# A change to a kernel

A Trainium2 kernel in raw Bass. Each change is traced through the code before it is run; then its result is given, and at the end why.

## The inputs

From the reference program:

~~~python
kernel_name = 'mk_gnn_preln_d4_gnn_r32_6f862b'
~~~

The reference program's inputs, by name, type and shape:

~~~text
x: float32 [3125, 256]
src: int32 [50000]
dst: int32 [50000]
edge_type_2: int32 [50000]
edge_type_8: int32 [50000]
L0_gnn_Wp1: float32 [256, 256]
L0_gnn_bp1: float32 [256]
L0_gnn_Wm1: float32 [256, 512]
L0_gnn_bm1: float32 [256]
L0_gnn_Wm2: float32 [256, 512]
L0_gnn_bm2: float32 [256]
L0_gnn_Wm3: float32 [256, 512]
L0_gnn_bm3: float32 [256]
L0_gnn_ln2_g: float32 [256]
L0_gnn_ln2_b: float32 [256]
L0_gnn_ln3_g: float32 [256]
L0_gnn_ln3_b: float32 [256]
L1_gnn_w_in: float32 [256, 256]
L1_gnn_b_in: float32 [256]
L1_gnn_wq: float32 [3, 256, 256]
L1_gnn_wk: float32 [3, 256, 256]
L1_gnn_wv: float32 [3, 256, 256]
L1_gnn_wp: float32 [3, 256, 256]
L1_gnn_bp: float32 [3, 256]
L2_gnn_W_rel: float32 [2, 256, 256]
L2_gnn_b_rel: float32 [2, 256]
L2_gnn_W_ih: float32 [1024, 256]
L2_gnn_b_ih: float32 [1024]
L2_gnn_b_hh: float32 [1024]
L2_gnn_W1: float32 [128, 256]
L2_gnn_b1: float32 [128]
L2_gnn_W2: float32 [128, 128]
L2_gnn_b2: float32 [128]
L2_gnn_W3: float32 [256, 128]
L2_gnn_b3: float32 [256]
L3_gnn_weight: float32 [8, 256, 256]
L3_gnn_sl_w: float32 [256, 256]
L3_gnn_sl_b: float32 [256]
~~~

## The kernel

This version passes the check below. Parts that the changes do not touch are left out, as marked.

~~~python
from contextlib import ExitStack
import concourse.bass as bass
from concourse import mybir
F32 = mybir.dt.float32
BF16 = mybir.dt.bfloat16
I32 = mybir.dt.int32
ALU = mybir.AluOpType
ACT = mybir.ActivationFunctionType
AX_X = mybir.AxisListType.X
P = 128
N = 3125
E = 50000
D = 256
K2 = D // P
TILES = -(-E // P)
BLOCKS = -(-N // P)
NODES = BLOCKS * P
RING = 8
UNROLL = 2 * RING
STEPS = -(-(TILES + BLOCKS - 1) // UNROLL) * UNROLL
SPAD = 512
CHUNKS = SPAD // P
assert TILES <= SPAD and STEPS <= SPAD
NCOL = 400
NGROUP = NODES // NCOL
TRS = 5
ROW = D + 1
EPS = 1e-5
RESET = -2e38
LOW = -1e30
SM_EPS = 1e-9
LAYERS = 3
FAR = 1e6
FUNCS = {"Relu": ACT.Relu, "Copy": ACT.Copy, "Sqrt": ACT.Sqrt, "Identity": ACT.Identity,
         "Sigmoid": ACT.Sigmoid, "Tanh": ACT.Tanh}
REL2, REL8 = 2, 8
GROUPS = [
# ... lines 38 to 44 left out
BIASES = ["bp1", "bm1", "bm2", "bm3", "ln2_g", "ln2_b", "ln3_g", "ln3_b", "b_in", "bp_0", "bp_1", "bp_2",
# ... lines 46 to 77 left out
def ln(src, centred, squares):
    return [("dense", "mean", [src], "M", "Copy", None), ("centre", src, centred, squares),
            ("dense", "mean", [squares], "M", "Sqrt", None), ("recip",)]
def gnn_kernel(nc, edges, xT, weights, biases, out, table, table_rel, table_typ, spill, resets):
    PLAN = plan()
    FIRST = {kind: [n for n, s in enumerate(PLAN) if s[0] == kind][0] for kind in {s[0] for s in PLAN}}
    with ExitStack() as ctx:
        def sb(name, shape, dt=F32):
            return ctx.enter_context(nc.sbuf_tensor(name, shape, dt))
        def sem(name):
            return ctx.enter_context(nc.semaphore(name))
        X = sb("X", [P, K2, NODES])
        H = sb("H", [P, K2, NODES])
        B = sb("B", [P, K2, NODES])
        C = sb("C", [P, K2, NODES])
        AM = sb("AM", [P, BLOCKS * ROW + NODES])
        A = AM[:, 0:BLOCKS * ROW].rearrange("p (b r) -> p b r", r=ROW)
        M = AM[:, BLOCKS * ROW:].rearrange("p (o n) -> p o n", o=1)
        G = AM[:, 0:BLOCKS * 3 * D // 2].bitcast(BF16).rearrange("p (b s d) -> p b s d", s=3, d=D)
        BIG = {"X": X, "H": H, "B": B, "C": C, "M": M}
        def window(h, c):
            return C[:, c, h * 4 * P:(h + 1) * 4 * P]
        W = sb("W", [P, max(sum(k * m for _, k, m in g) for g in GROUPS)])
        Wfold = sb("Wfold", [P, 2, K2, D])
        bias = sb("bias", [P, len(BIASES), K2])
        ring = sb("ring", [P, RING, ROW])
        work = sb("work", [P, 2 * TRS * D])
        stage_in = work[:, 0:TRS * D].rearrange("p (k d) -> p k d", d=D)
        stage_out = work[:, TRS * D:].rearrange("p (k d) -> p k d", d=D)
        ohot = work[:, 0:RING * P].rearrange("p (k e) -> p k e", e=P)
        ohot_bf = work[:, 0:RING * P // 2].bitcast(BF16).rearrange("p (k e) -> p k e", e=P)
        back = work[:, 1024:1536].rearrange("p (k d) -> p k d", d=D)
        junk = work[:, 1536:1792]
        resetw = work[:, 1792:2304].bitcast(BF16).rearrange("p (h e) -> p h e", h=2)
        ohT = work[:, 2304:2432].bitcast(BF16).rearrange("p (k e) -> p k e", e=P)
        ident = sb("ident", [P, P])
        identb = sb("identb", [P, P], BF16)
        ones = sb("ones", [P, P])
        meanw = sb("meanw", [P, K2, P])
        epsc = sb("epsc", [P, 1])
# ... lines 118 to 133 left out
        sm_a = stage_in[:, 0:2, :].rearrange("p a d -> p (a d)").rearrange("p (c e) -> p c e", e=P)
        sm_b = stage_in[:, 2:4, :].rearrange("p a d -> p (a d)").rearrange("p (c e) -> p c e", e=P)
        sm_c = stage_out[:, 0:2, :].rearrange("p a d -> p (a d)").rearrange("p (c e) -> p c e", e=P)
        PS = ctx.enter_context(nc.psum_tensor("PS", [P, 8, 512], F32))
        PSB = PS[:].rearrange("p b e -> p (b e)").bitcast(BF16).rearrange("p (b e) -> p b e", b=8)
        flatB = B[:].rearrange("p c n -> p (c n)")
        flatC = C[:].rearrange("p c n -> p (c n)")
        flatH = H[:].rearrange("p c n -> p (c n)")
        edge_int = flatB[:, 0:6 * SPAD].bitcast(I32).rearrange("p (a c e) -> p a c e", a=6, e=P)
        scratch = flatB[:, 6 * SPAD:7 * SPAD]
        counts = flatB[:, 7 * SPAD:7 * SPAD + 32]
        small = flatB[:, 7 * SPAD + 32:7 * SPAD + 224].rearrange("p (j b) -> p j b", b=32)
        bound = flatB[:, 7 * SPAD + 224:7 * SPAD + 224 + BLOCKS + 1]
        ge2 = flatB[:, 7 * SPAD + 256:7 * SPAD + 256 + BLOCKS]
# ... lines 148 to 151 left out
        diag = flatH[:, 0:2 * SPAD].rearrange("p (a s) -> p a s", a=2)
        row128 = flatH[:, 2 * SPAD:3 * SPAD]
        pick = flatH[:, 3 * SPAD:7 * SPAD].rearrange("p (c s) -> p c s", c=CHUNKS)
        reset_flat = flatH[:, 7 * SPAD:7 * SPAD + SPAD // 2].bitcast(BF16)
        reset_bf = reset_flat.rearrange("p (c e) -> p c e", e=P)
        def flat_of(rows):
            return (rows if isinstance(rows, bass.AP) else rows[:]).rearrange("p c e -> p (c e)")
        def wide(k):
            base, at = (flatB, k) if k < 3 else (flatC, k - 3)
            return base[:, at * REL8 * D:(at + 1) * REL8 * D]
        wview = {}
        for g in GROUPS:
            at = 0
# ... lines 165 to 170 left out
        def bias_of(name, c):
            return bias[:, BIASES.index(name), c:c + 1]
        stage_done = sem("stage_done")
# ... lines 174 to 190 left out
        slot_free = sem("slot_free")
        spilled = [sem(f"spilled{k}") for k in range(RING)]
        passed = sem("passed")
# ... lines 194 to 198 left out
        oh_made = sem("oh_made")
        oh_tr = sem("oh_tr")
        oht_in = sem("oht_in")
        expanded = sem("expanded")
        summed = sem("summed")
        added = sem("added")
        moved = sem("moved")
        stored = sem("stored")
        block = ctx.enter_context(nc.Block())
        def before(n, kinds):
            return sum(1 for s in PLAN[:n] if s[0] in kinds)
        def groups_before(n):
            return (sum(NGROUP * halves_out(s) for s in PLAN[:n] if s[0] == "dense")
                    + 4 * BLOCKS * before(n, ("table8",)))
        def halves_out(s):
            return 1 if s[1] in ("mean", "W1", "W2") else 2
        TR = ("table", "untranspose", "split")
        TR8 = TR + ("table8",)
        EDGE = ("maxpool", "score", "attend", "sum")
        GATHERS = ("maxpool", "score", "sum")
        SUMS = ("maxpool", "attend", "sum")
        split_step = sem("split_step")
        def pe_hands(n):
            return 4 * before(n, ("steps",)) + before(n, ("fold",)) + 6 * before(n, ("softmax",))
        def dve_hands(n):
            return 4 * before(n, ("steps",)) + 5 * before(n, ("softmax",))
        def one(rows, at):
            return rows[bass.ds(at, 1)].rearrange("o p d -> (o p) d")
        def begin(eng, n):
            if n:
                eng.wait_ge(stage_done, n)
        def block_regs(eng, s, count=4):
            regs = nc.values_load_multi_w_load_instructions(
                blk[0:1, bass.ds(s, count)], engines=(eng.engine,), min_val=0, max_val=BLOCKS - 1,
                skip_runtime_bounds_check_because="the table is cut to the last block")[1]
            return regs
        @block.gpsimd
        def _(pool):
# ... lines 237 to 240 left out
            pool.memset(carry[:], LOW)
            pool.memset(ident[:], 0.0).then_inc(consts, 1)
            pool.iota(iota_row[:], pattern=[[1, P]], base=0, channel_multiplier=0,
                      allow_small_or_imprecise_dtypes=True)
            pool.iota(tail[:], pattern=[[P, CHUNKS]], base=0, channel_multiplier=1,
                      allow_small_or_imprecise_dtypes=True)
            pool.wait_ge(consts, 1)
            pool.affine_select(out=ident[:], in_=ident[:], compare_op=ALU.not_equal, fill=1.0, base=0,
                               pattern=[[-1, P]], channel_multiplier=1).then_inc(consts, 1)
            pool.wait_ge(consts, 2)
            pool.tensor_copy(identb[:], ident[:]).then_inc(consts, 1)
            for n, s in enumerate(PLAN):
                if s[0] not in ("maxpool", "score", "sum"):
                    continue
                begin(pool, n)
                gathers = before(n, ("maxpool", "score", "sum")) * STEPS
                uses = before(n, EDGE) * STEPS
                spills = 1 + before(n, ("score",)) * (STEPS // RING)
                src = {"rel": table_rel, "typ": table_typ}.get(s[-1], table)
                ids = idx[s[-1]] if s[0] == "sum" else idx["src"]
                with pool.Fori(0, STEPS // UNROLL) as i:
                    for h in range(2):
                        pool.wait_ge(slot_free, i * UNROLL + (uses + h * RING + 1))
                        pool.tensor_copy(idx_now[:, h, :], ids[:, bass.ds(i * UNROLL + h * RING, RING)]).then_inc(staged, 1)
                        pool.wait_ge(staged, i * 2 + (gathers // RING + h + 1))
                        for k in range(RING):
                            pool.wait_ge(slot_free, i * UNROLL + (uses + h * RING + k + 1))
                            if s[0] == "score":
                                pool.wait_ge(spilled[k], i * 32 + 16 * (spills + h))
                            pool.sem_inc(passed, 1)
                            pool.indirect_dma_start(
                                ring[:, k, 0:D], None, src,
                                bass.IndirectOffsetOnAxis(ap=idx_now[:, h, k:k + 1], axis=0)).then_inc(gathered[k], 16)
        @block.sync
        def _(sp):
# ... lines 276 to 357 left out
        def _(act):
            for n, s in enumerate(PLAN):
                if s[0] == "dense":
# ... lines 361 to 364 left out
                    with act.Fori(0, NGROUP // 2) as i:
                        for j in range(2 * halves):
# ... lines 367 to 377 left out
                            nc.scalar.activation(dst[:, j % halves, cols], PS[:, bank, 0:NCOL], fn, **more).then_inc(mm_out, 1)
                    act.wait_ge(mm_out, g0 + NGROUP * halves + 4)
                    act.sem_inc(stage_done, 1)
                elif s[0] in TR:
                    begin(act, n)
                    u = before(n, TR8) * BLOCKS
                    with act.Fori(0, BLOCKS // TRS) as i:
                        for k in range(TRS):
                            act.wait_ge(tr_done, i * TRS + (u + k + 1))
                            dst = stage_in[:, k, :]
                            if s[0] == "untranspose":
                                src = A[:, bass.ds(i * TRS + k, 1), 0:D].rearrange("p o d -> p (o d)")
                                if s[1]:
                                    nc.scalar.activation(dst, src, ACT.Copy, scale=rcol[:, bass.ds(i * TRS + k, 1)]).then_inc(tr_in, 1)
                                else:
                                    nc.scalar.activation(dst, src, ACT.Copy).then_inc(tr_in, 1)
                            else:
                                src = BIG[s[1]][:, :, bass.ds(i * (TRS * P) + k * P, P)]
                                nc.scalar.activation(dst.rearrange("p (c e) -> p c e", c=K2), src, ACT.Copy).then_inc(tr_in, 1)
                elif s[0] == "centre":
                    h0 = 2 * before(n, ("centre",))
                    for c in range(K2):
                        act.wait_ge(half_ready, h0 + c + 1)
                        last = nc.scalar.activation(BIG[s[3]][:, c, :], BIG[s[2]][:, c, :], ACT.Square)
                    last.then_inc(stage_done, 1)
                elif s[0] == "tanh":
                    begin(act, n)
                    nc.scalar.activation(BIG[s[1]][:], BIG[s[1]][:], ACT.Tanh).then_inc(stage_done, 1)
                elif s[0] == "table8":
                    g0 = groups_before(n)
                    with act.Fori(0, BLOCKS // TRS) as i:
                        for k in range(TRS):
                            act.wait_ge(tabled[k], i * 16 + 16 * (1 + before(n, ("table",)) * (BLOCKS // TRS)))
                            for q in range(4):
                                act.wait_ge(mm_done, i * (4 * TRS) + (g0 + 4 * k + q + 1))
                                nc.scalar.activation(wide(k)[:, q * 512:(q + 1) * 512], PS[:, (4 * k + q) % 8, :],
                                                     ACT.Copy).then_inc(mm_out, 1)
                elif s[0] == "fold":
                    act.wait_ge(from_pe, pe_hands(n) + 1)
                    for f in range(2):
                        for c in range(K2):
                            last = nc.scalar.activation(Wfold[:, f, c, :], PS[:, 2 * f + c, 0:D], ACT.Copy)
                    last.then_inc(stage_done, 1)
                elif s[0] == "maxpool":
                    m = before(n, ("maxpool",)) * STEPS
                    with act.Fori(0, STEPS // RING) as i:
                        for k in range(RING):
                            act.wait_ge(back_tr, i * RING + (m + k + 1 + 8))
                            act.wait_ge(summed, i * RING + (m + k + 1 - 2 + RING))
                            nc.scalar.activation(back[:, k % 2, :], PS[:, 4 + k % 2, 0:D], ACT.Copy).then_inc(back_in, 1)
                elif s[0] == "score":
                    q = before(n, ("score",)) * STEPS
                    with act.Fori(0, STEPS // RING) as i:
                        for k in range(RING):
                            act.wait_ge(oh_tr, i * RING + (q + k + 1 + RING))
                            act.wait_ge(expanded, i * RING + (q + k + 1))
                            nc.scalar.activation(ohT[:, k % 2, :], PSB[:, k % 2, 0:P], ACT.Copy).then_inc(oht_in, 1)
                elif s[0] == "softmax":
                    act.wait_ge(arg_ready, before(n, ("softmax",)) + 1)
                    nc.scalar.activation(sm_a, sm_c, ACT.Exp).then_inc(exp_done, 1)
        @block.tensor
        def _(pe):
            pe.wait_ge(consts, 3)
            for n, s in enumerate(PLAN):
# ... lines 442 to 535 left out
                elif s[0] == "maxpool":
                    begin(pe, n)
                    u = before(n, EDGE) * STEPS
                    g0 = before(n, GATHERS) * (STEPS // RING)
                    oh0 = before(n, EDGE) * (STEPS // 4)
                    m = before(n, ("maxpool",)) * STEPS
                    a0 = before(n, SUMS) * STEPS
                    def to_features(i, h):
                        pe.wait_ge(win_max, i * 2 + (m // 4 + h + 1))
                        for k4 in range(4):
                            k = 4 * h + k4
                            pe.wait_ge(gathered[k], i * 16 + 16 * (g0 + 1))
                            for c in range(K2):
                                last = nc.tensor.transpose(PS[:, 2 * h + c, k4 * P:(k4 + 1) * P],
                                                           ring[:, k, c * P:(c + 1) * P], ident[:])
                            last.then_inc(slot_free, 1)
                    def to_edges(i, k):
                        pe.wait_ge(back_in, i * RING + (m + k + 1))
                        for c in range(K2):
                            last = nc.tensor.transpose(PS[:, 4 + k % 2, c * P:(c + 1) * P],
                                                       window(k // 4, c)[:, (k % 4) * P:(k % 4 + 1) * P], ident[:])
                        last.then_inc(back_tr, 1)
                    def to_nodes(i, k):
                        pe.wait_ge(back_in, i * RING + (m + k + 1 + 2))
                        pe.wait_ge(added, i * RING + (a0 + k + 1))
                        nc.tensor.matmul(PS[:, 6 + k % 2, 0:D], ohot[:, k, :], back[:, k % 2, :],
                                         start=True, stop=True).then_inc(summed, 1)
                    def body(i, final):
                        for h in range(2):
                            if h == 0:
                                to_features(i, 1)
                            elif not final:
                                to_features(i + 1, 0)
                            pe.wait_ge(win_max, i * 2 + (m // 4 + h + 1 + 2))
                            pe.wait_ge(oh_made, i * 2 + (oh0 + h + 1))
                            to_edges(i, 4 * h)
                            for k in range(4 * h, 4 * h + 4):
                                if k % 4 < 3:
                                    to_edges(i, k + 1)
                                to_nodes(i, k)
# ... lines 576 to 579 left out
                elif s[0] == "score":
# ... lines 581 to 584 left out
                    def turn(i, k):
                        if k % 4 == 0:
                            pe.wait_ge(oh_made, i * 2 + (oh0 + k // 4 + 1))
                        pe.wait_ge(oht_in, i * RING + (q + k + 1))
                        nc.tensor.transpose(PSB[:, k % 2, 0:P], ohot_bf[:, k, :], identb[:]).then_inc(oh_tr, 1)
                    def body(i, final):
                        for k in range(RING):
                            if k % 4 == 0:
                                blocks = block_regs(pe, i * RING + k)
                            if k < RING - 1:
                                turn(i, k + 1)
                            elif not final:
                                turn(i + 1, 0)
                            pe.wait_ge(oht_in, i * RING + (q + k + 1 + 2))
                            pe.wait_ge(slot_free, i * RING + (u + k + 1 + 4))
                            for part in range(3):
                                rows = G[:, bass.ds(blocks[k % 4], 1), part, :].rearrange("p o d -> p (o d)")
                                last = nc.tensor.matmul(PS[:, 2 + k % 4, 0:D], ohT[:, k % 2, :], rhs=rows,
                                                        start=(part == 0), stop=(part == 2))
                            last.then_inc(expanded, 1)
                    turn(0, 0)
                    with pe.Fori(0, STEPS // RING - 1) as i:
                        body(i, False)
                    body(STEPS // RING - 1, True)
                elif s[0] in ("sum", "attend"):
                    begin(pe, n)
                    landed = reloaded if s[0] == "attend" else gathered
                    g0 = before(n, ("attend",) if s[0] == "attend" else GATHERS) * (STEPS // RING)
                    oh0 = before(n, EDGE) * (STEPS // 4)
                    a0 = before(n, SUMS) * STEPS
                    with pe.Fori(0, STEPS // RING) as i:
                        for k in range(RING):
                            if k % 4 == 0:
                                pe.wait_ge(oh_made, i * 2 + (oh0 + k // 4 + 1))
                            pe.wait_ge(landed[k], i * 16 + 16 * (g0 + 1))
                            pe.wait_ge(added, i * RING + (a0 + k + 1 - 4 + 2))
                            nc.tensor.matmul(PS[:, k % 4, 0:ROW], ohot[:, k, :], ring[:, k, :],
                                             start=True, stop=True).then_inc(slot_free, 1)
        @block.vector
        def _(dve):
            done = [0]
            def link(ins):
                done[0] += 1
                ins.then_inc(vec, 1)
                dve.wait_ge(vec, done[0])
            V = nc.vector
            V.memset(ring[:, :, D:ROW], 1.0).then_inc(slot_free, RING)
            V.memset(rcol[:], 0.0).then_inc(mm_out, 4)
            for s_, c_ in ((tr_done, TRS), (tr_out, TRS), (win_max, 2), (back_tr, 8), (back_in, 2), (oh_tr, RING),
                           (oht_in, 2), (expanded, 2), (summed, RING), (added, 2), (moved, 1)):
                dve.sem_inc(s_, c_)
            def one_hots(i, h, loc, scale=None, bf=False):
                if scale is None:
                    to = (ohot_bf if bf else ohot)[:, 4 * h:4 * h + 4, :]
                    at = loc[:, bass.ds(i * RING + 4 * h, 4)].rearrange("p (k o) -> p k o", o=1).to_broadcast([P, 4, P])
                    row = iota_row[:].rearrange("p (o e) -> p o e", o=1).to_broadcast([P, 4, P])
                    V.tensor_tensor(to, row, at, ALU.is_equal).then_inc(oh_made, 1)
                else:
                    for k in range(4 * h, 4 * h + 4):
                        last = V.tensor_scalar(ohot[:, k, :], iota_row[:], loc[:, bass.ds(i * RING + k, 1)],
                                               scale[:, bass.ds(i * RING + k, 1)], ALU.is_equal, ALU.mult)
                    last.then_inc(oh_made, 1)
            for n, s in enumerate(PLAN):
# ... lines 648 to 719 left out
                elif s[0] == "centre":
                    begin(dve, n)
                    for c in range(K2):
                        V.tensor_tensor(BIG[s[2]][:, c, :], BIG[s[1]][:, c, :], M[:, 0, :], ALU.subtract).then_inc(half_ready, 1)
                elif s[0] == "recip":
                    begin(dve, n)
                    V.reciprocal(M[:, 0, :], M[:, 0, :]).then_inc(stage_done, 1)
                elif s[0] == "relu_mul":
                    begin(dve, n)
                    for c in range(K2):
                        last = V.scalar_tensor_tensor(BIG[s[1]][:, c, :], BIG[s[2]][:, c, :], 0.0, M[:, 0, :], ALU.max, ALU.mult)
                    last.then_inc(stage_done, 1)
                elif s[0] == "affine":
                    begin(dve, n)
# ... lines 734 to 736 left out
                    link(last)
                    for c in range(K2):
                        last = V.tensor_scalar(x[:, c, :], x[:, c, :], bias_of(s[3], c), None, ALU.add)
                    last.then_inc(stage_done, 1)
                elif s[0] in ("add", "mul"):
                    begin(dve, n)
                    V.tensor_tensor(BIG[s[1]][:], BIG[s[1]][:], BIG[s[2]][:], ALU.add if s[0] == "add" else ALU.mult)\
                     .then_inc(stage_done, 1)
                elif s[0] == "add_relu":
                    begin(dve, n)
                    link(V.tensor_tensor(BIG[s[1]][:], BIG[s[1]][:], BIG[s[2]][:], ALU.add))
                    V.tensor_scalar(BIG[s[1]][:], BIG[s[1]][:], 0.0, None, ALU.max).then_inc(stage_done, 1)
                elif s[0] in TR:
                    u = before(n, TR8) * BLOCKS
                    v = before(n, TR) * BLOCKS
                    t = before(n, ("table",)) * (BLOCKS // TRS)
                    with dve.Fori(0, BLOCKS // TRS) as i:
                        for k in range(TRS):
# ... lines 755 to 759 left out
                            elif s[0] == "untranspose":
                                V.tensor_copy(BIG[s[2]][:, :, bass.ds(i * (TRS * P) + k * P, P)],
                                              PS[:, k, 0:D].rearrange("p (c e) -> p c e", c=K2)).then_inc(tr_out, 1)
                            else:
                                parts = [G[:, bass.ds(i * TRS + k, 1), a, :].rearrange("p o d -> p (o d)") for a in range(3)]
                                rest = stage_out[:, k, :]
                                b0 = before(n, ("split",)) * 4 * BLOCKS
                                for a in range(2):
                                    V.tensor_copy(parts[a], PS[:, k, 0:D] if a == 0 else rest).then_inc(split_step, 1)
                                    dve.wait_ge(split_step, i * (4 * TRS) + (b0 + 4 * k + 2 * a + 1))
                                    V.tensor_tensor(rest, PS[:, k, 0:D] if a == 0 else rest, parts[a], ALU.subtract)\
# ... lines 771 to 776 left out
                elif s[0] == "table8":
                    begin(dve, n)
                    u = before(n, TR8) * BLOCKS
                    with dve.Fori(0, BLOCKS // TRS) as i:
                        for k in range(TRS):
                            dve.wait_ge(tr_done, i * TRS + (u + k + 1))
                            V.tensor_copy(stage_in[:, k, :].rearrange("p (c e) -> p c e", c=K2),
                                          H[:, :, bass.ds(i * (TRS * P) + k * P, P)]).then_inc(tr_in, 1)
                elif s[0] == "maxpool":
                    begin(dve, n)
                    u = before(n, EDGE) * STEPS
                    m = before(n, ("maxpool",)) * STEPS
                    a0 = before(n, SUMS) * STEPS
                    link(V.memset(A, 0.0))
                    def scans(i, h):
                        dve.wait_ge(win_max, i * 2 + (m // 4 + h + 2))
                        dve.wait_ge(back_tr, i * RING + (m + 4 * h + 4))
                        dve.wait_ge(slot_free, i * RING + (u + 4 * h + 4 + RING))
                        dve.wait_ge(reset_in[h], i * 16 + 16 * (m // RING + 1))
                        for c in range(K2):
                            last = V.tensor_tensor_scan(window(h, c), resetw[:, h, :], PS[:, 2 * h + c, :],
                                                        window(1 - h, c)[:, 4 * P - 1:4 * P], ALU.add, ALU.max)
                        last.then_inc(win_max, 1)
                        one_hots(i, h, eloc)
                    def body(i, final):
                        for h in range(2):
                            if h == 0:
                                scans(i, 1)
                            elif not final:
                                scans(i + 1, 0)
                            blocks = block_regs(dve, i * RING + 4 * h)
                            for k in range(4 * h, 4 * h + 4):
                                dve.wait_ge(summed, i * RING + (m + k + 1 + RING))
                                dve.wait_ge(added, i * RING + (a0 + k + 2))
                                to = A[:, bass.ds(blocks[k % 4], 1), 0:D].rearrange("p o d -> p (o d)")
                                V.tensor_tensor(to, to, PS[:, 6 + k % 2, 0:D], ALU.add).then_inc(added, 1)
                    scans(0, 0)
                    with dve.Fori(0, STEPS // RING - 1) as i:
                        body(i, False)
                    body(STEPS // RING - 1, True)
                    dve.wait_ge(added, a0 + STEPS + 2)
                    dve.sem_inc(stage_done, 1)
                elif s[0] == "score":
# ... lines 820 to 823 left out
                    def body(i, final):
                        dve.wait_ge(moved, i + (q // RING + 1))
                        for h in range(2):
                            for k in range(4 * h, 4 * h + 4):
                                dve.wait_ge(expanded, i * RING + (q + k + 1 + 2))
                                dve.wait_ge(gathered[k], i * 16 + 16 * (g0 + 1))
                                dve.wait_ge(slot_free, i * RING + (u + k + RING))
                                V.tensor_tensor_reduce(junk, PS[:, 2 + k % 4, 0:D], ring[:, k, 0:D], 1.0, 0.0,
                                                       ALU.mult, ALU.add, score8[:, k:k + 1]).then_inc(slot_free, 1)
                            if not final:
                                one_hots(i + 1, h, dloc, bf=True)
                        dve.wait_ge(slot_free, i * RING + (u + RING + RING))
                        V.tensor_copy(score[:, bass.ds(i * RING, RING)], score8[:]).then_inc(moved, 1)
                    for h in range(2):
                        one_hots(0, h, dloc, bf=True)
                    with dve.Fori(0, STEPS // RING - 1) as i:
                        body(i, False)
                    body(STEPS // RING - 1, True)
                elif s[0] in ("sum", "attend"):
                    begin(dve, n)
                    u = before(n, EDGE) * STEPS
                    a0 = before(n, SUMS) * STEPS
                    link(V.memset(A, 0.0))
                    scale = score if s[0] == "attend" else None
                    def body(i, final):
                        for h in range(2):
                            blocks = block_regs(dve, i * RING + 4 * h)
                            for k in range(4 * h, 4 * h + 4):
                                dve.wait_ge(slot_free, i * RING + (u + k + 1 + RING))
                                dve.wait_ge(added, i * RING + (a0 + k + 2))
                                to = A[:, bass.ds(blocks[k % 4], 1), :].rearrange("p o d -> p (o d)")
                                V.tensor_tensor(to, to, PS[:, k % 4, 0:ROW], ALU.add).then_inc(added, 1)
                            if not final:
                                one_hots(i + 1, h, dloc, scale)
                    for h in range(2):
                        one_hots(0, h, dloc, scale)
                    with dve.Fori(0, STEPS // RING - 1) as i:
                        body(i, False)
                    body(STEPS // RING - 1, True)
                    dve.wait_ge(added, a0 + STEPS + 2)
                    total = A[:, :, D:ROW].rearrange("p b o -> p (b o)")
                    if s[0] == "attend":
                        link(V.tensor_scalar(rcol[:], total, SM_EPS, None, ALU.add))
                    else:
                        link(V.tensor_scalar(rcol[:], total, 1.0, None, ALU.max))
                    V.reciprocal(rcol[:], rcol[:]).then_inc(stage_done, 1)
                elif s[0] == "softmax":
                    f0 = pe_hands(n)
# ... lines 872 to 878 left out
                    dve.wait_ge(from_pe, f0 + 2)
                    V.tensor_tensor_scan(carry[0:1, 1:SPAD + 1], rowhas[0:1, 0, :], PS[0:1, 1, :], LOW, ALU.add, ALU.max).then_inc(to_pe, 1)
                    dve.wait_ge(from_pe, f0 + 3)
                    link(V.tensor_copy(carry_col[:], PS[:, 2, 0:CHUNKS]))
# ... lines 883 to 903 left out
def edge_rows(src, dst, type2, type8):
    import numpy as np
    pad = SPAD * P - E
    d = np.concatenate([np.full(1, -1, np.int32), dst, np.full(pad + 1, 9999, np.int32)])
    zero = np.zeros(pad, np.int32)
    rest = [np.concatenate([a, zero]) for a in (src, type2, type8)]
    return np.stack([d[1:-1], d[:-2], d[2:], *rest])
def kernel(**inputs):
# ... lines 912 to 915 left out
    def halves(w):
        return w.reshape(w.shape[0] // P, P, w.shape[1]).transpose(1, 0, 2)
    def group(ws):
        return np.concatenate([halves(w).reshape(P, -1) for w in ws], axis=1)
# ... lines 920 to 943 left out
    def put(name, v):
        arrays[name] = np.ascontiguousarray(v)
        return nc.dram_tensor(name, v.shape, mybir.dt.from_np(v.dtype), kind="ExternalInput").ap()
    e = put("edges", edge_rows(a["src"], a["dst"], a["edge_type_2"], a["edge_type_8"]))
    args = [e, put("xT", xT), [put(f"w{i}", v) for i, v in enumerate(w)], put("bias_in", bias)]
    args.append(nc.dram_tensor("outT", (P, K2, N), F32, kind="ExternalOutput").ap())
    for name, shape, dt in (("table", (NODES, D), F32), ("table_rel", (REL2 * NODES, D), F32),
                            ("table_typ", (REL8 * NODES, D), F32), ("spill", (STEPS, P, D), F32), ("resets", (SPAD, P), BF16)):
        args.append(nc.dram_tensor(name, shape, dt, kind="Internal").ap())
# ... lines 953 to 957 left out
~~~

## The check

Each version is built for the chip and then run in the instruction-level simulator with its race detector on. The run must end, and the outputs must be finite and agree with the reference within bounds. A version can fail by a data race, a semaphore race, a deadlock, NaN or inf, wrong values, a read of memory that it has not written, or a refusal by the build. The simulator fills memory that was never written with NaN and refuses most reads of bytes that still belong to an earlier tile. The race detector takes semaphore waits and drains, with what follows from them, as order. Queue order serves between TensorE's matmuls and transposes, except in the row-tile case below; on another engine it does not order a compute instruction's write after an earlier compute instruction's read, whatever the distance. It also counts as data races, when nothing orders them, two engines on one PSUM bank and 32-partition quadrant, reads included; two matmuls from different row tiles of one tiling mode into one bank and quadrant; and two Pool instructions in which different Q7 cores both read or both write the same 16 partitions, the cores being counted from each operand's start partition. A wait on an engine's compute instruction covers its earlier compute instructions. Most reads of SBUF or PSUM bytes last written under another tensor's name are refused, padding included.

## Change 1, to the kernel above

~~~diff
--- before.py
+++ after.py
@@ -87,11 +87,13 @@
         def sem(name):
             return ctx.enter_context(nc.semaphore(name))
         X = sb("X", [P, K2, NODES])
-        H = sb("H", [P, K2, NODES])
+        HC = sb("HC", [P, 2 * K2 * NODES])
+        H = HC[:, 0:K2 * NODES].rearrange("p (c n) -> p c n", c=K2)
+        C = HC[:, K2 * NODES:].rearrange("p (c n) -> p c n", c=K2)
         B = sb("B", [P, K2, NODES])
-        C = sb("C", [P, K2, NODES])
         AM = sb("AM", [P, BLOCKS * ROW + NODES])
         A = AM[:, 0:BLOCKS * ROW].rearrange("p (b r) -> p b r", r=ROW)
+        A2 = HC[:, 2 * K2 * NODES - BLOCKS * ROW:].rearrange("p (b r) -> p b r", r=ROW)
         M = AM[:, BLOCKS * ROW:].rearrange("p (o n) -> p o n", o=1)
         G = AM[:, 0:BLOCKS * 3 * D // 2].bitcast(BF16).rearrange("p (b s d) -> p b s d", s=3, d=D)
         BIG = {"X": X, "H": H, "B": B, "C": C, "M": M}
@@ -108,6 +110,7 @@
         ohot_bf = work[:, 0:RING * P // 2].bitcast(BF16).rearrange("p (k e) -> p k e", e=P)
         back = work[:, 1024:1536].rearrange("p (k d) -> p k d", d=D)
         junk = work[:, 1536:1792]
+        odd_rows = work[:, 1024:1024 + 2 * ROW].rearrange("p (k r) -> p k r", r=ROW)
         resetw = work[:, 1792:2304].bitcast(BF16).rearrange("p (h e) -> p h e", h=2)
         ohT = work[:, 2304:2432].bitcast(BF16).rearrange("p (k e) -> p k e", e=P)
         ident = sb("ident", [P, P])
@@ -137,8 +140,8 @@
         PS = ctx.enter_context(nc.psum_tensor("PS", [P, 8, 512], F32))
         PSB = PS[:].rearrange("p b e -> p (b e)").bitcast(BF16).rearrange("p (b e) -> p b e", b=8)
         flatB = B[:].rearrange("p c n -> p (c n)")
-        flatC = C[:].rearrange("p c n -> p (c n)")
-        flatH = H[:].rearrange("p c n -> p (c n)")
+        flatC = HC[:, K2 * NODES:]
+        flatH = HC[:, 0:K2 * NODES]
         edge_int = flatB[:, 0:6 * SPAD].bitcast(I32).rearrange("p (a c e) -> p a c e", a=6, e=P)
         scratch = flatB[:, 6 * SPAD:7 * SPAD]
         counts = flatB[:, 7 * SPAD:7 * SPAD + 32]
@@ -155,7 +158,7 @@
         reset_flat = flatH[:, 7 * SPAD:7 * SPAD + SPAD // 2].bitcast(BF16)
         reset_bf = reset_flat.rearrange("p (c e) -> p c e", e=P)
         def flat_of(rows):
-            return (rows if isinstance(rows, bass.AP) else rows[:]).rearrange("p c e -> p (c e)")
+            return rows[:, :, :].rearrange("p c e -> p (c e)")
         def wide(k):
             base, at = (flatB, k) if k < 3 else (flatC, k - 3)
             return base[:, at * REL8 * D:(at + 1) * REL8 * D]
@@ -202,6 +205,10 @@
         expanded = sem("expanded")
         summed = sem("summed")
         added = sem("added")
+        even_added = sem("even_added")
+        odd_out = sem("odd_out")
+        odd_added = sem("odd_added")
+        cleared = sem("cleared")
         moved = sem("moved")
         stored = sem("stored")
         block = ctx.enter_context(nc.Block())
@@ -216,7 +223,6 @@
         TR8 = TR + ("table8",)
         EDGE = ("maxpool", "score", "attend", "sum")
         GATHERS = ("maxpool", "score", "sum")
-        SUMS = ("maxpool", "attend", "sum")
         split_step = sem("split_step")
         def pe_hands(n):
             return 4 * before(n, ("steps",)) + before(n, ("fold",)) + 6 * before(n, ("softmax",))
@@ -227,7 +233,7 @@
         def begin(eng, n):
             if n:
                 eng.wait_ge(stage_done, n)
-        def block_regs(eng, s, count=4):
+        def block_regs(eng, s, count=RING):
             regs = nc.values_load_multi_w_load_instructions(
                 blk[0:1, bass.ds(s, count)], engines=(eng.engine,), min_val=0, max_val=BLOCKS - 1,
                 skip_runtime_bounds_check_because="the table is cut to the last block")[1]
@@ -250,6 +256,19 @@
             pool.wait_ge(consts, 2)
             pool.tensor_copy(identb[:], ident[:]).then_inc(consts, 1)
             for n, s in enumerate(PLAN):
+                if s[0] == "attend":
+                    begin(pool, n)
+                    e0 = before(n, ("attend",)) * (STEPS // 2)
+                    pool.memset(A2, 0.0).then_inc(cleared, 1)
+                    pool.wait_ge(cleared, before(n, ("attend",)) + 1)
+                    with pool.Fori(0, STEPS // RING) as i:
+                        blocks = block_regs(pool, i * RING)
+                        for k in range(1, RING, 2):
+                            pool.wait_ge(odd_out, i * (RING // 2) + (e0 + k // 2 + 1 + 2))
+                            pool.wait_ge(odd_added, i * (RING // 2) + (e0 + k // 2 + 2))
+                            pool.sem_inc(passed, 1)
+                            to = A2[:, bass.ds(blocks[k], 1), :].rearrange("p o d -> p (o d)")
+                            pool.tensor_tensor(to, to, odd_rows[:, k // 2 % 2, :], ALU.add).then_inc(odd_added, 1)
                 if s[0] not in ("maxpool", "score", "sum"):
                     continue
                 begin(pool, n)
@@ -402,7 +421,7 @@
                     last.then_inc(stage_done, 1)
                 elif s[0] == "tanh":
                     begin(act, n)
-                    nc.scalar.activation(BIG[s[1]][:], BIG[s[1]][:], ACT.Tanh).then_inc(stage_done, 1)
+                    nc.scalar.activation(BIG[s[1]][:, :, :], BIG[s[1]][:, :, :], ACT.Tanh).then_inc(stage_done, 1)
                 elif s[0] == "table8":
                     g0 = groups_before(n)
                     with act.Fori(0, BLOCKS // TRS) as i:
@@ -432,6 +451,15 @@
                             act.wait_ge(oh_tr, i * RING + (q + k + 1 + RING))
                             act.wait_ge(expanded, i * RING + (q + k + 1))
                             nc.scalar.activation(ohT[:, k % 2, :], PSB[:, k % 2, 0:P], ACT.Copy).then_inc(oht_in, 1)
+                elif s[0] == "attend":
+                    begin(act, n)
+                    u = before(n, EDGE) * STEPS
+                    e0 = before(n, ("attend",)) * (STEPS // 2)
+                    with act.Fori(0, STEPS // RING) as i:
+                        for k in range(1, RING, 2):
+                            act.wait_ge(slot_free, i * RING + (u + k + 1 + RING))
+                            act.wait_ge(odd_added, i * (RING // 2) + (e0 + k // 2 + 1))
+                            nc.scalar.activation(odd_rows[:, k // 2 % 2, :], PS[:, k % 4, 0:ROW], ACT.Copy).then_inc(odd_out, 1)
                 elif s[0] == "softmax":
                     act.wait_ge(arg_ready, before(n, ("softmax",)) + 1)
                     nc.scalar.activation(sm_a, sm_c, ACT.Exp).then_inc(exp_done, 1)
@@ -539,7 +567,7 @@
                     g0 = before(n, GATHERS) * (STEPS // RING)
                     oh0 = before(n, EDGE) * (STEPS // 4)
                     m = before(n, ("maxpool",)) * STEPS
-                    a0 = before(n, SUMS) * STEPS
+                    a0 = before(n, ("maxpool", "sum")) * STEPS
                     def to_features(i, h):
                         pe.wait_ge(win_max, i * 2 + (m // 4 + h + 1))
                         for k4 in range(4):
@@ -588,9 +616,8 @@
                         pe.wait_ge(oht_in, i * RING + (q + k + 1))
                         nc.tensor.transpose(PSB[:, k % 2, 0:P], ohot_bf[:, k, :], identb[:]).then_inc(oh_tr, 1)
                     def body(i, final):
+                        blocks = block_regs(pe, i * RING)
                         for k in range(RING):
-                            if k % 4 == 0:
-                                blocks = block_regs(pe, i * RING + k)
                             if k < RING - 1:
                                 turn(i, k + 1)
                             elif not final:
@@ -598,7 +625,7 @@
                             pe.wait_ge(oht_in, i * RING + (q + k + 1 + 2))
                             pe.wait_ge(slot_free, i * RING + (u + k + 1 + 4))
                             for part in range(3):
-                                rows = G[:, bass.ds(blocks[k % 4], 1), part, :].rearrange("p o d -> p (o d)")
+                                rows = G[:, bass.ds(blocks[k], 1), part, :].rearrange("p o d -> p (o d)")
                                 last = nc.tensor.matmul(PS[:, 2 + k % 4, 0:D], ohT[:, k % 2, :], rhs=rows,
                                                         start=(part == 0), stop=(part == 2))
                             last.then_inc(expanded, 1)
@@ -608,16 +635,20 @@
                     body(STEPS // RING - 1, True)
                 elif s[0] in ("sum", "attend"):
                     begin(pe, n)
+                    e0 = before(n, ("attend",)) * (STEPS // 2)
                     landed = reloaded if s[0] == "attend" else gathered
                     g0 = before(n, ("attend",) if s[0] == "attend" else GATHERS) * (STEPS // RING)
                     oh0 = before(n, EDGE) * (STEPS // 4)
-                    a0 = before(n, SUMS) * STEPS
+                    a0 = before(n, ("maxpool", "sum")) * STEPS
                     with pe.Fori(0, STEPS // RING) as i:
                         for k in range(RING):
                             if k % 4 == 0:
                                 pe.wait_ge(oh_made, i * 2 + (oh0 + k // 4 + 1))
                             pe.wait_ge(landed[k], i * 16 + 16 * (g0 + 1))
-                            pe.wait_ge(added, i * RING + (a0 + k + 1 - 4 + 2))
+                            if s[0] == "sum":
+                                pe.wait_ge(added, i * RING + (a0 + k + 1 - 4 + 2))
+                            else:
+                                pe.wait_ge(odd_out if k % 2 else even_added, i * (RING // 2) + (e0 + k // 2 + 1))
                             nc.tensor.matmul(PS[:, k % 4, 0:ROW], ohot[:, k, :], ring[:, k, :],
                                              start=True, stop=True).then_inc(slot_free, 1)
         @block.vector
@@ -631,7 +662,8 @@
             V.memset(ring[:, :, D:ROW], 1.0).then_inc(slot_free, RING)
             V.memset(rcol[:], 0.0).then_inc(mm_out, 4)
             for s_, c_ in ((tr_done, TRS), (tr_out, TRS), (win_max, 2), (back_tr, 8), (back_in, 2), (oh_tr, RING),
-                           (oht_in, 2), (expanded, 2), (summed, RING), (added, 2), (moved, 1)):
+                           (oht_in, 2), (expanded, 2), (summed, RING), (added, 2), (moved, 1), (even_added, 2),
+                           (odd_out, 2), (odd_added, 2)):
                 dve.sem_inc(s_, c_)
             def one_hots(i, h, loc, scale=None, bf=False):
                 if scale is None:
@@ -740,12 +772,12 @@
                     last.then_inc(stage_done, 1)
                 elif s[0] in ("add", "mul"):
                     begin(dve, n)
-                    V.tensor_tensor(BIG[s[1]][:], BIG[s[1]][:], BIG[s[2]][:], ALU.add if s[0] == "add" else ALU.mult)\
+                    V.tensor_tensor(BIG[s[1]][:, :, :], BIG[s[1]][:, :, :], BIG[s[2]][:, :, :], ALU.add if s[0] == "add" else ALU.mult)\
                      .then_inc(stage_done, 1)
                 elif s[0] == "add_relu":
                     begin(dve, n)
-                    link(V.tensor_tensor(BIG[s[1]][:], BIG[s[1]][:], BIG[s[2]][:], ALU.add))
-                    V.tensor_scalar(BIG[s[1]][:], BIG[s[1]][:], 0.0, None, ALU.max).then_inc(stage_done, 1)
+                    link(V.tensor_tensor(BIG[s[1]][:, :, :], BIG[s[1]][:, :, :], BIG[s[2]][:, :, :], ALU.add))
+                    V.tensor_scalar(BIG[s[1]][:, :, :], BIG[s[1]][:, :, :], 0.0, None, ALU.max).then_inc(stage_done, 1)
                 elif s[0] in TR:
                     u = before(n, TR8) * BLOCKS
                     v = before(n, TR) * BLOCKS
@@ -786,7 +818,7 @@
                     begin(dve, n)
                     u = before(n, EDGE) * STEPS
                     m = before(n, ("maxpool",)) * STEPS
-                    a0 = before(n, SUMS) * STEPS
+                    a0 = before(n, ("maxpool", "sum")) * STEPS
                     link(V.memset(A, 0.0))
                     def scans(i, h):
                         dve.wait_ge(win_max, i * 2 + (m // 4 + h + 2))
@@ -799,16 +831,16 @@
                         last.then_inc(win_max, 1)
                         one_hots(i, h, eloc)
                     def body(i, final):
+                        blocks = block_regs(dve, i * RING)
                         for h in range(2):
                             if h == 0:
                                 scans(i, 1)
                             elif not final:
                                 scans(i + 1, 0)
-                            blocks = block_regs(dve, i * RING + 4 * h)
                             for k in range(4 * h, 4 * h + 4):
                                 dve.wait_ge(summed, i * RING + (m + k + 1 + RING))
                                 dve.wait_ge(added, i * RING + (a0 + k + 2))
-                                to = A[:, bass.ds(blocks[k % 4], 1), 0:D].rearrange("p o d -> p (o d)")
+                                to = A[:, bass.ds(blocks[k], 1), 0:D].rearrange("p o d -> p (o d)")
                                 V.tensor_tensor(to, to, PS[:, 6 + k % 2, 0:D], ALU.add).then_inc(added, 1)
                     scans(0, 0)
                     with dve.Fori(0, STEPS // RING - 1) as i:
@@ -842,17 +874,24 @@
                 elif s[0] in ("sum", "attend"):
                     begin(dve, n)
                     u = before(n, EDGE) * STEPS
-                    a0 = before(n, SUMS) * STEPS
+                    a0 = before(n, ("maxpool", "sum")) * STEPS
+                    e0 = before(n, ("attend",)) * (STEPS // 2)
                     link(V.memset(A, 0.0))
                     scale = score if s[0] == "attend" else None
                     def body(i, final):
+                        blocks = block_regs(dve, i * RING)
                         for h in range(2):
-                            blocks = block_regs(dve, i * RING + 4 * h)
                             for k in range(4 * h, 4 * h + 4):
+                                if s[0] == "attend" and k % 2:
+                                    continue
                                 dve.wait_ge(slot_free, i * RING + (u + k + 1 + RING))
-                                dve.wait_ge(added, i * RING + (a0 + k + 2))
-                                to = A[:, bass.ds(blocks[k % 4], 1), :].rearrange("p o d -> p (o d)")
-                                V.tensor_tensor(to, to, PS[:, k % 4, 0:ROW], ALU.add).then_inc(added, 1)
+                                to = A[:, bass.ds(blocks[k], 1), :].rearrange("p o d -> p (o d)")
+                                if s[0] == "attend":
+                                    dve.wait_ge(even_added, i * (RING // 2) + (e0 + k // 2 + 2))
+                                    V.tensor_tensor(to, to, PS[:, k % 4, 0:ROW], ALU.add).then_inc(even_added, 1)
+                                else:
+                                    dve.wait_ge(added, i * RING + (a0 + k + 2))
+                                    V.tensor_tensor(to, to, PS[:, k % 4, 0:ROW], ALU.add).then_inc(added, 1)
                             if not final:
                                 one_hots(i + 1, h, dloc, scale)
                     for h in range(2):
@@ -860,7 +899,12 @@
                     with dve.Fori(0, STEPS // RING - 1) as i:
                         body(i, False)
                     body(STEPS // RING - 1, True)
-                    dve.wait_ge(added, a0 + STEPS + 2)
+                    if s[0] == "attend":
+                        dve.wait_ge(even_added, e0 + STEPS // 2 + 2)
+                        dve.wait_ge(odd_added, e0 + STEPS // 2 + 2)
+                        link(V.tensor_tensor(A, A, A2, ALU.add))
+                    else:
+                        dve.wait_ge(added, a0 + STEPS + 2)
                     total = A[:, :, D:ROW].rearrange("p b o -> p (b o)")
                     if s[0] == "attend":
                         link(V.tensor_scalar(rcol[:], total, SM_EPS, None, ALU.add))
~~~

### Trace

1. The diff hunk by hunk.
- Buffers: `HC` replaces `H` and `C`. `A2` is the last 25*257 floats of `HC`.
- `odd_rows` is `work[:, 1024:1538]`, two slots of 257.
- `flatC`, `flatH`, `flat_of`: views of `HC`.
- Semaphores `even_added`, `odd_out`, `odd_added`, `cleared` are new. `SUMS` is gone, so `a0` counts maxpool and sum only.
- `block_regs` loads 8 values, and its calls move to the top of each body, indexed `blocks[k]`.
- Pool attend: memset of `A2`, then odd-step adds from `odd_rows`.
- tanh, add, mul, add_relu: slicing form only.
- ACT attend: copies PS banks 1 and 3 to `odd_rows`.
- PE: attend waits on `odd_out` or `even_added`.
- DVE initial increments: 2 each for three semaphores.
- DVE attend: skips odd k, increments `even_added`, then adds `A2` into `A`.

2. Constants. TILES = 391, BLOCKS = 25, NODES = 3200, STEPS = 416. `K2 * NODES` = 6400, so `HC` has 12800 floats, the size of the two old tensors. `A2` has 6425 floats from 12800 - 6425 = 6375. That reaches 25 floats into H, namely c = 1, nodes 3175 to 3199. Do these carry data? N is 3125, so they are padding nodes. The output tensor is `(P, K2, N)`, and real node columns stop at 3124. The overlap replaces padding with finite sums. Whether C is live across attend depends on the plan, which is left out; no fault is claimed there.

3. First use of `A2`. Pool runs `begin(pool, n)`, `pool.memset(A2, 0.0).then_inc(cleared, 1)` and waits for `before + 1`. The name `HC` owns the bytes, and the memset covers all 6425. The explicit wait also orders the Q7 cores. The adds use partitions 0 to 127 for all operands, all SBUF, so no PSUM operand reaches Pool.

4. `odd_rows`, floats 1024 to 1537 of `work`. `ohot` ends at 1024 and `resetw` starts at 1792, so neither is touched. `junk` starts at 1536 and shares two floats, but it is used in score and ACT enters attend by `begin(act, n)`. All are views of `work`, so the name matches. Closed by that begin.

5. Odd chain, with j = k // 2 and e0 = 0 for the first attend. Initial values are 2.
- ACT, k = 1 (j = 0): `slot_free >= u + 10`, which is eight initial plus matmuls 0 and 1. `odd_added >= 1` holds. It raises `odd_out` to 3.
- Pool, k = 1: `odd_out >= 3`, `odd_added >= 2`, add, value 3.
- ACT, k = 5 (j = 2): slot 0 again, `odd_added >= 3`, so add 0 is finished. Correct.
- PE, k = 5: bank 1 again, `odd_out >= 3`, so copy 0 is finished. Correct.
- Middle trip, i = 20, k = 3: global j = 81. Pool waits for `odd_out >= 84`, its own copy included, and `odd_added >= 83`, add 80 included.
- Last, i = 51, k = 7: j = 207. The final value is 210, and DVE waits for `e0 + 208 + 2` = 210. Correct.

6. Even chain. DVE at k = 0 waits for `even_added >= 2`, at k = 2 for 3, at k = 4 for 4. PE at k = 4 waits for `even_added >= 3`, so the read of bank 0 by add 0 is over. The last value is also 210. ACT reads banks 1 and 3 while DVE reads banks 0 and 2, and PE returns to a bank only after its reader. No bank is shared at once. No deadlock appears: each wait names an earlier step's product.

7. `added` with `SUMS` removed. maxpool and sum still add 416 each and attend adds none, so `before(n, ("maxpool", "sum")) * STEPS` agrees with the real count at all uses printed. The final wait for sum is `a0 + STEPS + 2`. Closed.

8. `passed` gains 208 increments per attend. Any waiter on it would lie in left-out lines, so nothing is concluded. The register loads of eight values cover step indices i * 8 to i * 8 + 7, at most 415, within the same table as before.

9. Waits dropped along with the skipped odd steps. The DVE body in attend begins its inner loop with `if s[0] == "attend" and k % 2: continue`. That also skips `dve.wait_ge(slot_free, i * RING + (u + k + 1 + RING))` for k = 1, 3, 5, 7. After k = 0..3 comes `one_hots(i + 1, h, dloc, scale)`. For attend, scale is `score`, so that helper runs `V.tensor_scalar(ohot[:, k, :], ...)` for all four k from 4h to 4h + 3. Its loop contains no wait.

The reader of those bytes is PE: `nc.tensor.matmul(PS[:, k % 4, 0:ROW], ohot[:, k, :], ring[:, k, :], ...).then_inc(slot_free, 1)`. Is matmul 3 finished before `ohot[:, 3, :]` is rewritten?

10. Run by hand at i = 0, h = 0. DVE's last wait on PE is at k = 2: `slot_free >= u + 2 + 1 + 8` = u + 11. That value means matmuls 0, 1 and 2 have completed. Matmul 3 raises it to u + 12, and before the change the k = 3 trip required exactly u + 12. The remaining DVE wait is `even_added >= e0 + 3`, met by DVE's own increments. The next DVE instruction group writes `ohot` slots 0, 1, 2 and 3.

Slots 0 to 2 are covered. Slot 3 is not: matmul 3 reads it for step 3 while DVE may write step 11's one-hot. PE may also be held before matmul 3 by `landed[3]`, a DMA arrival that DVE does not observe.

11. Could another path order it? ACT's wait for u + 12 feeds `odd_out`, then Pool's `odd_added`. DVE looks at `odd_added` only after all bodies. `oh_made` runs from DVE to PE, the wrong direction for this write after read. `even_added` carries nothing from matmul 3. For h = 1, the last wait is k = 6, u + 15, while slot 7's reader gives u + 16. At i = 20, h = 0 the figures are u + 171 awaited and u + 172 needed. The final body has no one_hots, so the gap exists in trips 0 to 50, twice per trip.

12. The tail. `link(V.tensor_tensor(A, A, A2, ALU.add))` follows both final waits, and its link orders the read of `total`. The final `odd_added` wait implies every matmul and copy ended, so leaving the stage is ordered.

13. Weighing. The queue handshakes and buffer extents close, and the plan's use of C is unseen. The certain fault is the missing ordering between attend matmul 4h + 3 reading `ohot[:, 4h + 3, :]` and DVE's rewrite of it for the next trip. It is unordered from the first attend trip on any schedule, even if the values happen to survive. The forecast is a data race in SBUF on `work`, between TensorE and VectorE.

Verdict before the run: it fails with a data race (chance of passing: 4 in 100).

### Result

The version failed with a data race.

~~~text
RaceCondition: Single-core race (core 0)
WRITE(work) without proper synchronization with prior op READ(work) which is PE instruction #8841, but this WRITE is only synchronized with PE instructions through #8840.
Prior Instruction I-8616 :  PE Matmult wait:S[odd_out]>=R[PE_tmp_8610] out=[dt.float32@PS_set+1536:[[4096, 128], [1, 257]]] in=[dt.float32@ring_set+771:[[2056, 128], [1, 257]], dt.float32@work_set+384:[[2560, 128], [1, 128]]] start_tensor_calc=True stop_tensor_calc=True tile_size=(128, 128) tile_position=(0, 0)  update:S[slot_free]++1
Current Instruction I-13466 : DVE TensorScalarPtr out=[dt.float32@work_set+384:[[2560, 128], [1, 128]]] in=[dt.float32@iota_row_set:[[128, 128], [1, 128]], dt.float32@dloc_set:R[DVE_tmp_13471][[512, 128], [1, 1]], dt.float32@score_set:R[DVE_tmp_13473][[512, 128], [1, 1]]] op0=AluOpType.is_equal reverse0=False op1=AluOpType.mult reverse1=False apply_transpose=False is_tensor_scalar_addr=False is_scalar_tensor_tensor=False is_tensor_tensor_scan=False negate_second_output=False  update:S[oh_made]++1
~~~

## Trying a fix

Steps 9 and 10 found it: `work_set+384` is `ohot[:, 3, :]`, PE #8841 is matmul 3, and DVE's order stops at #8840, matmul 2. Putting the `slot_free` wait before `continue` gives both halves of every trip their missing order, without new counts.

~~~diff
--- before.py
+++ after.py
@@ -883,7 +883,7 @@
                         for h in range(2):
                             for k in range(4 * h, 4 * h + 4):
+                                dve.wait_ge(slot_free, i * RING + (u + k + 1 + RING))
                                 if s[0] == "attend" and k % 2:
                                     continue
-                                dve.wait_ge(slot_free, i * RING + (u + k + 1 + RING))
                                 to = A[:, bass.ds(blocks[k], 1), :].rearrange("p o d -> p (o d)")
                                 if s[0] == "attend":
~~~

At i = 0, DVE now waits for u + 12 before rewriting slots 0 to 3 and for u + 16 before slots 4 to 7, so every matmul reader is covered. Matmuls 3 and 7 need only one-hots already made and earlier ACT and Pool steps, so no cycle arises. The remaining risk is `A2` over C and part of H, whose liveness rests on the left-out plan; passing is likely. Chance of passing: 82 in 100.

The patched version passed the check.

The pass confirms that the missing order was the fault and that nothing else in this version fails the check; it was not run on a chip. The patch cures the fault and keeps the change; the refill gives up starting before its group's last matmul. The forecast's "need only one-hots already made" leaves out `pe.wait_ge(landed[k], ...)`: the matmuls also need the reload, which does not make a cycle in the run.

## Why change 1 failed

The deciding rule, given by the check, is that a write after another engine's read must be ordered after that read by semaphore waits or a drain, directly or through other engines. The scaled branch of `one_hots` has no wait of its own; before the change, the last step of each group of four supplied it as a side effect of preparing its own add.

A chip is exposed too: the Trainium skill's architecture page calls unsynchronized concurrent access to the same memory by independent engines a real hazard. Whether values would come out wrong there was not tried.

The trace in hindsight. The forecast was right. Steps 9 and 10 decided it, and step 11 rightly ruled out a path through `odd_out` and `odd_added`. Step 1 lists `flat_of` among the views of `HC`; it is a helper that flattens the rows it is given. Step 4 passes over `back`, `stage_in`, `stage_out` and `sm_c`, which also overlap `odd_rows`; its closing by `begin(act, n)` serves those views too, given that each earlier stage raises `stage_done` after its last use of them. Step 2 on the use of C and step 8 on waiters for `passed` rested on left-out lines. The patched version's pass settles both doubts for the simulator, as it does the `odd_rows` and `A2` handshakes. The gap at h = 1 is not named by the message; it follows from the code and the repair covers it.

To carry over. When loop steps are moved to other engines by skipping them, list every wait the skipped trips made and check whether a later access, such as the refill of a group of slots, relied on any of them.
